# A change to a kernel

A Trainium2 kernel in raw Bass. Each change is traced through the code before it is run; then its result is given, and at the end why.

## The inputs

From the reference program:

~~~python
kernel_name = 'mk_seq_preln_d1_jaxref_r8_d3a063'
~~~

The reference program's inputs, by name, type and shape:

~~~text
L0_attn_hidden_states: float32 [16, 256, 128]
L0_attn_attn_norm_w: float32 [128]
L0_attn_Wq: float32 [128, 64]
L0_attn_Wk: float32 [128, 64]
L0_attn_Wv: float32 [128, 128]
L0_attn_Wg: float32 [128, 128]
L0_attn_Wgk1: float32 [128, 16]
L0_attn_Wgk2: float32 [16, 64]
L0_attn_bgk2: float32 [64]
L0_attn_gnorm_w: float32 [32]
L0_attn_Wo: float32 [128, 128]
L0_attn_mlp_norm_w: float32 [128]
L0_attn_W_gate: float32 [128, 352]
L0_attn_W_up: float32 [128, 352]
L0_attn_W_down: float32 [352, 128]
L0_ffn_ew: float32 [6, 3]
L0_ffn_act_w: float32 [6]
L0_ffn_We: float32 [20, 128, 128]
L0_ffn_be: float32 [20, 128]
L0_ffn_Wq: float32 [6, 128, 128]
L0_ffn_Wk: float32 [6, 128, 128]
L0_ffn_Wv: float32 [6, 128, 128]
L0_ffn_Wo: float32 [6, 128, 128]
L0_ffn_ln_g: float32 [128]
L0_ffn_ln_b: float32 [128]
~~~

## The kernel

This version passes the check below. Parts that the changes do not touch are left out, as marked.

~~~python
from contextlib import ExitStack
import numpy as np
import concourse.bass as bass
from concourse import mybir
ALU = mybir.AluOpType
ACT = mybir.ActivationFunctionType
AX_X = mybir.AxisListType.X
F32 = mybir.dt.float32
F32R = mybir.dt.float32r
BF16 = mybir.dt.bfloat16
U32 = mybir.dt.uint32
P = 128
D = 128
BATCH, T = 16, 256
# ... lines 15 to 23 left out
TPI = 4
# ... lines 25 to 28 left out
H, DH = 8, 16
# ... lines 30 to 36 left out
JH = H // 2
HALF = P // 2
# ... lines 39 to 41 left out
MCOLS = 2 * MROW * JH
# ... lines 43 to 47 left out
IN, OUT = 3, 7
EARLY = 3
# ... lines 50 to 59 left out
GRAPH = graph()
LOGS = "natural_log_exp_and_others"
# ... lines 62 to 85 left out
def build(nc, a, consts, out):
    ds = bass.ds
    with ExitStack() as ctx:
# ... lines 89 to 92 left out
        bank = [ctx.enter_context(nc.psum_tensor(f"bank{n}", [P, 512], F32)) for n in range(8)]
        def quads(n):
            return bank[n][:, :].rearrange("p (t d) -> p t d", t=4)
# ... lines 96 to 129 left out
        mst = [sb(f"mst{n}", [P, JH, T], BF16) for n in range(2)]
        ones = sb("ones", [P, P], BF16)
# ... lines 132 to 224 left out
        def names(text):
            return {n: sem(n) for n in text.split()}
        def chain(name, events):
            one, events = sem(name), events.split()
            return {e: Event(one, k + 1, len(events)) for k, e in enumerate(events)}
        L = names("x_first x_half x_in const_in wa_in gk_in wo_in mlp_in cols_in nodew_in scal_in ln_in")
        S = names("wa_ok we_t we_c fold_ps fold_ok be_c "
                  "bias_w wz_ok am0 eps_ok one_ok ones_ok heads_ok scaled_ok prep_d")
        A = names("xn_ok h_ok hT_ps hT_ok z_ps b_ps eb_ok qkp_ps qke_ok qbd_ok "
                  "v_ps v_ok g_ps eg_ok sg_ok keT_ps keT_ok kv_ps am_ok "
# ... lines 235 to 269 left out
        class Step:
            def __init__(self, n):
# ... lines 272 to 274 left out
                self.last = self.c == NODES - 1
# ... lines 276 to 282 left out
        def node_slots(body):
            for t in range(EARLY, STEPS + W_AT):
                body(*stages(t))
        def stages(t):
            return (t, *(at_slot(t, n) for n in (0, S_AT, M_AT, X_AT, D_AT, Z_AT, W_AT)))
# ... lines 288 to 317 left out
        def final_scale(eng, w):
# ... lines 319 to 321 left out
            eng.tensor_tensor(fyn, fyn, lng[:, 0:1, :].to_broadcast([P, KT, D]), ALU.mult).then_inc(B["fg_ok"].sem, 1)
            eng.wait_ge(B["fg_ok"].sem, B["fg_ok"].at(f))
            eng.tensor_tensor(fyn, fyn, lng[:, 1:2, :].to_broadcast([P, KT, D]), ALU.add).then_inc(B["fb_ok"].sem, 1)
# ... lines 325 to 328 left out
        def _(sp):
# ... lines 330 to 347 left out
            def stack(a):
# ... lines 349 to 351 left out
                for blk, (k, q) in enumerate(((K_HI, Q_HI), (K_HI, Q_LO), (K_LO, Q_HI))):
# ... lines 353 to 356 left out
                    for s in range(2):
                        to = HALF * s + DH * blk
                        sp.dma_start(st[r][to:to + DH, :, :].bitcast(F32),
                                     hl[a.n % 2][HALF * s:HALF * s + HALF, k:q + 1:q - k, :].bitcast(F32))\
                            .then_inc(stacked[r], 16)
            def maxima_rows(m):
# ... lines 363 to 365 left out
                else:
                    sp.wait_ge(S["ones_ok"], 3)
                sp.wait_ge(B["mt_ok"], m.n + 1)
                for s in range(2):
                    of = s * MROW * JH
                    sp.dma_start(mst[m.n % 2][HALF * s:HALF * s + MROW, :, :], mrows[m.n % 2][of:of + MROW * JH, :]).then_inc(m_in[m.n % 2], 16)
            def phase(t, a, s, m, x, d, z, w):
                if m is not None:
                    maxima_rows(m)
                if a is not None:
                    stack(a)
            for t in range(EARLY):
                phase(*stages(t))
            node_slots(phase)
# ... lines 380 to 383 left out
        def _(pool):
            pool.memset(ones[:, :], 1.0).then_inc(S["ones_ok"], 1)
            for n in range(2):
                pool.memset(mst[n][:, :, :], 0.0).then_inc(S["ones_ok"], 1)
            pool.dma_start(scal[:, 0:18], a["L0_ffn_ew"].rearrange("a b -> (a b)").partition_broadcast(P)).then_inc(L["scal_in"], 16)
            pool.dma_start(scal[:, 18:24], a["L0_ffn_act_w"].partition_broadcast(P)).then_inc(L["scal_in"], 16)
            pool.dma_start(lng[:, 0, :], a["L0_ffn_ln_g"].partition_broadcast(P)).then_inc(L["ln_in"], 16)
            pool.dma_start(lng[:, 1, :], a["L0_ffn_ln_b"].partition_broadcast(P)).then_inc(L["ln_in"], 16)
            pool.memset(eps_col[:, :], RMS_EPS).then_inc(S["eps_ok"], 1)
            pool.memset(one_col[:, :], 1.0).then_inc(S["one_ok"], 1)
            pool.memset(am, 0.0).then_inc(S["am0"], 1)
            pool.wait_ge(L["const_in"], 16)
            pool.tensor_copy(identb[:, :], ident).then_inc(S["ones_ok"], 1)
            def first(f, i, k, j):
                if k is not None:
                    pool.wait_ge(A["sg_ok"], k + 1)
                    pool.wait_ge(A["sq_ok"].sem, A["sq_ok"].at(k))
                    pool.tensor_tensor(osb, osb, sg, ALU.mult).then_inc(A["t1_ok"], 1)
                if i is not None:
                    if k is not None:
# ... lines 404 to 409 stand in the diff
                if k is not None:
                    tiles = xall[:, ds(TPI * k, TPI), :]
                    pool.tensor_tensor(tiles, x2, tiles, ALU.add).then_inc(A["res_ok"], 1)
            def split(a):
                to = hl[a.n % 2]
                old = at_slot(a.n, 2)
                if old is not None:
                    pool.wait_ge(stacked[old.n % STACKS], 96 * old.uses(STACKS))
                pool.wait_ge(B["qk_ok"], a.n + 1)
                pool.tensor_tensor(to[:, 0::2, :], qk[a.n % 2], one_col[:, :].unsqueeze(2).to_broadcast([P, 2, T]), ALU.mult)\
                    .then_inc(B["hi_ok"], 1)
                pool.wait_ge(B["hi_ok"], a.n + 1)
                pool.tensor_tensor(to[:, 1::2, :], qk[a.n % 2], to[:, 0::2, :].bitcast(F32), ALU.subtract)\
                    .then_inc(B["lo_ok"], 1)
            def split_maxima(m):
                old = at_slot(m.n, 2)
                if old is not None:
                    pool.wait_ge(B["mt_ps"], old.n + 1)
                pool.wait_ge(B["max_ok"], m.n * UNITS + UNITS)
                flat = mx[m.n % 2].rearrange("p (t s j) -> p t s j", t=KT, s=2)
                rest = mrest.rearrange("p (t s j) -> p t s j", t=KT, s=2)
                hi, mid, low = (mxp[m.n % 2][:, :, :, i, :] for i in range(MROW))
                one = one_col[:, :].unsqueeze(2).unsqueeze(3).to_broadcast([P, KT, 2, JH])
# ... lines 433 to 439 left out
            def stack_heads():
# ... lines 441 to 447 left out
                for c in range(NODES):
                    pool.tensor_tensor(w_res[:, c, :], we_raw[:, GRAPH[c]["e"][0], :], scal[:, 3 * c:3 * c + 1].to_broadcast([P, D]), ALU.mult)
                    n = pool.tensor_tensor(w_out[:, c, :], wo_raw[:, c, :], scal[:, 18 + c:19 + c].to_broadcast([P, D]), ALU.mult)
                n.then_inc(S["scaled_ok"], 1)
            def value_ones():
                pool.wait_ge(S["fold_ok"], NODES)
                pool.wait_ge(S["bias_ps"].sem, S["bias_ps"].at(0))
                for n in range(VALS):
                    v = vaug[n].rearrange("p k (h w) -> p k h w", w=VW)
                    pool.memset(v[:, :, :, DH + 1:], 0.0)
                    pool.memset(v[:, :, :, DH:DH + 1], 1.0).then_inc(B["vones"], 1)
            pool.wait_ge(S["one_ok"], 1)
            slots(pool, first, {0: stack_heads, ITERS - 1: value_ones})
            def phase(t, a, s, m, x, d, z, w):
                if m is not None:
                    split_maxima(m)
                if w is not None and w.last and w.n < STEPS - 1:
                    final_scale(pool, w)
                    pool.wait_ge(B["out_ok"], w.f + 1)
                    pool.dma_start(out_d[w.f], xall[:, w.f * KT:w.f * KT + KT, :]).then_inc(B["out_stored"], 16)
                here = z is not None and z.last and z.n < STEPS - 1
                if here:
                    final_norm(pool, z)
                    final_root(pool, z)
# ... lines 472 to 478 stand in the diff
        @block.scalar
        def _(act):
            act.dma_start(wgk1, a["L0_attn_Wgk1"]).then_inc(L["gk_in"], 16)
            act.dma_start(wgk2, a["L0_attn_Wgk2"]).then_inc(L["gk_in"], 16)
            act.dma_start(cols[:, 0:1], col(a["L0_attn_attn_norm_w"])).then_inc(L["cols_in"], 16)
            act.dma_start(bgk[:, :], a["L0_attn_bgk2"].partition_broadcast(P)).then_inc(L["gk_in"], 16)
            act.dma_start(cols[:, 1:2], col(a["L0_attn_mlp_norm_w"])).then_inc(L["cols_in"], 16)
            for h in range(GH):
                act.dma_start(cols[DV * h:DV * h + DV, 2:3], col(a["L0_attn_gnorm_w"])).then_inc(L["cols_in"], 16)
            act.preload_act_table_set(LOGS)
            act.wait_ge(S["gk1_t"].sem, S["gk1_t"].at(0))
            act.activation(wgk1T, bank[6][0:RANK, 0:P], ACT.Copy).then_inc(S["gk1_c"].sem, 1)
            def first(f, i, k, j):
                if i is not None:
                    act.wait_ge(A["qke_ok"], i + 1)
                    for h in range(GH):
                        n = act.activation(qbd[:, h, :], qe, ACT.Copy, scale=head_mask[:, h:h + 1])
# ... lines 496 to 516 stand in the diff
                if j is not None:
                    gate_tanh(j, 2)
                if k is not None:
                    act.wait_ge(A["nT_ps"], k + 1)
                    if j is not None:
                        act.wait_ge(A["up_ps"], j * MT + MT)
                    act.activation(nT, bank[5][:, :], ACT.Copy).then_inc(A["nT_ok"], 1)
                if f is not None:
                    act.wait_ge(A["hT_ps"], f + 1)
                    act.activation(hT, bank[5][:, :], ACT.Copy).then_inc(A["hT_ok"], 1)
                if f is None and i is None and k is not None:
                    phase(*stages(1))
                    return
                if i is not None or j is not None:
                    act.preload_act_table_set(LOGS)
                if f is None and i is None:
                    return
                if f is not None:
                    act.wait_ge(A["za_ok"].sem, A["za_ok"].at(f))
                    act.activation(za, za, ACT.Exp).then_inc(A["e_ok"].sem, 1)
# ... lines 537 to 556 left out
                if f is not None:
# ... lines 558 to 560 left out
                    act.activation(vsb, quads(4), ACT.Copy).then_inc(A["v_ok"], 1)
# ... lines 562 to 578 left out
            def gate_tanh(j, m):
                act.wait_ge(A["gate_ps"], j * MT + m + 1)
                if m == 2:
                    act.wait_ge(A["hid_ok"], j * MT + m - 1)
                act.activation(eg[0:MROWS[m], m % 2, :], bank[mlp_bank(m, j)][0:MROWS[m], :], ACT.Tanh, scale=0.5).then_inc(A["eg2_ok"], 1)
# ... lines 584 to 591 left out
            def exps(x, k):
                g, kt = unit(k)
                for e in range(2):
# ... lines 595 to 598 left out
                    to = probT[x.n % 2][:, kt * H:kt * H + H, :].rearrange("p (j s) q -> p j s q", s=2)[:, 2 * g:2 * g + 2, e, :]
                    act.activation(to, x_bank(x, k, e)[:, :].rearrange("p (j q) -> p j q", j=2), ACT.Exp).then_inc(B["exp_ok"], 1)
            def copy_node(z):
                act.wait_ge(B["node_ps"].sem, B["node_ps"].at(z.n))
                act.activation(node[:, z.lb, z.c, :], bank[OUT][:, T:2 * T], ACT.Identity, bias=bcol[:, z.c, 2:3])\
# ... lines 604 to 610 left out
            def copy_ctxT(d):
                act.wait_ge(B["ctxT_ps"].sem, B["ctxT_ps"].at(d.n))
                act.activation(ctxT, bank[OUT][:, 0:T], ACT.Copy).then_inc(B["ctxT_ok"].sem, 1)
# ... lines 614 to 620 left out
            def phase(t, a, s, m, x, d, z, w):
                if z is not None and not z.last:
                    copy_node(z)
                if x is not None:
                    exps(x, 0)
                if t - 2 in TAILS:
                    copy_xT(TAILS[t - 2], IN)
                if x is not None:
                    exps(x, 1)
                if t - 1 in TAILS:
                    inverse_root(ve3, rr3, TAILS[t - 1], "ve3_ok", "r3l", "r3a")
                if z is not None and z.last:
                    inverse_root(fve, fr, z.f, "fve_ok", "frl", "fra", B)
                if a is not None:
                    copy_qk(a)
                if x is not None:
                    exps(x, 2)
                if d is not None:
                    copy_ctxT(d)
                if m is not None:
                    copy_vals(m)
                if x is not None:
                    exps(x, 3)
                if z is not None and z.last:
                    final_rows(z)
            slots(act, first, {0: later_weights})
            act.preload_act_table_set(LOGS)
            node_slots(phase)
        @block.vector
        def _(dve):
            def scale_q(c):
                return scal[:, 3 * c:3 * c + 1]
            def first(f, i, k, j):
# ... lines 654 to 661 left out
                if k is not None:
                    dve.wait_ge(A["at_ps"].sem, A["at_ps"].at(k))
                    dve.wait_ge(A["xn_ok"], k + 1)
                    if j is not None:
                        dve.wait_ge(A["res_ok"], j + 1)
                    dve.tensor_tensor(x2, quads(5), xn, ALU.add).then_inc(A["x2_ok"].sem, 1)
                if isinstance(i, int) and i == 1:
                    scale_fold(4)
                    scale_fold(5)
                    biases()
                if f is not None:
                    if i is None:
                        dve.wait_ge(L["x_first"], 16)
                    elif isinstance(f, int) and f < ITERS // 2:
                        dve.wait_ge(L["x_half"], 16)
                    else:
                        dve.wait_ge(L["x_in"], 16)
                    for t in range(TPI):
                        n = dve.bn_stats(bst[:, t, :], xall[:, ds(TPI * f + t, 1), :])
                    n.then_inc(A["bn1"].sem, 1)
                    moments(bst, mv, sm, f, "bn1", "sm1", "sd1", "mv1")
# ... lines 683 to 692 stand in the diff
                    if i is not None:
                        dve.wait_ge(A["xn_ok"], i + 1)
                    dve.tensor_tensor(xs, rr[:, 0, :], ve[:, 1, :], ALU.mult).then_inc(A["xa_ok"], 1)
                    dve.wait_ge(A["xa_ok"], f + 1)
                    dve.tensor_tensor(xs, xs, rr[:, 1, :], ALU.mult)
                    for t in range(TPI):
                        n = dve.tensor_scalar(hh[:, t, :], xall[:, ds(TPI * f + t, 1), :].squeeze(1), mv[:, 0, t:t + 1], rr[:, 1, t:t + 1],
                                              ALU.subtract, ALU.mult)
                    n.then_inc(A["h_ok"], 1)
                    if i is None:
                        scale_first()
# ... lines 704 to 719 stand in the diff
                    dve.wait_ge(A["kv_ps"], 2 * i + 2)
                    for bb in range(BPI):
                        for c in range(3):
                            n = dve.scalar_tensor_tensor(kvs[:, bb, c, :], update(bb, c), ends(bb, c), state_mask, ALU.mult, ALU.mult)
                    n.then_inc(A["kvs_ok"].sem, 1)
                if j is not None:
                    silu_gate(j, 2)
                    times_up(j, 2)
                    if f is None and i is None and k is None:
                        maxes(stages(2)[2], 2)
                        maxes(stages(2)[2], 3)
                if i is not None:
                    for c, (got, did) in ((1, ("kvs_ok", "s2_ok")), (2, ("s2_ok", "s3_ok"))):
                        dve.wait_ge(A[got].sem, A[got].at(i))
                        for bb in range(BPI):
                            n = dve.scalar_tensor_tensor(kvs[:, bb, c, :], kvs[:, bb, c - 1, :], ends(bb, c), kvs[:, bb, c, :],
                                                         ALU.mult, ALU.add)
                        n.then_inc(A[did].sem, 1)
                    dve.wait_ge(A["eg_ok"], i + 1)
                    dve.scalar_tensor_tensor(sg, sg, 1.0, bank[0][:, :], ALU.add, ALU.mult).then_inc(A["sg_ok"], 1)
                if i is not None:
                    scores(i, 2)
                    scores(i, 3)
# ... lines 743 to 747 left out
                if f is not None:
                    dve.wait_ge(A["z_ps"], f + 1)
                    zps = bank[1][:, 0:TPI * QK].rearrange("p (t k) -> p t k", t=TPI)
                    dve.tensor_tensor(zb, zps, bgk[:, :].unsqueeze(1).to_broadcast([P, TPI, QK]), ALU.add).then_inc(A["zb_ok"].sem, 1)
# ... lines 752 to 782 left out
            def add_mlp(j):
# ... lines 784 to 786 left out
                dve.tensor_tensor(tiles, quads(mlp_bank(6, j)), tiles, ALU.add).then_inc(A["x1_ok"], 1)
# ... lines 788 to 804 left out
            def silu_gate(j, m):
                n = MROWS[m]
                dve.wait_ge(A["eg2_ok"], j * MT + m + 1)
                dve.scalar_tensor_tensor(eg[0:n, m % 2, :], eg[0:n, m % 2, :], 1.0, bank[mlp_bank(m, j)][0:n, :], ALU.add, ALU.mult)\
                    .then_inc(A["si_ok"], 1)
            def times_up(j, m):
                n = MROWS[m]
                dve.wait_ge(A["up_ps"], j * MT + m + 1)
                dve.wait_ge(A["si_ok"], j * MT + m + 1)
                dve.tensor_tensor(hid[0:n, m, :], bank[mlp_bank(MT + m, j)][0:n, :], eg[0:n, m % 2, :], ALU.mult).then_inc(A["hid_ok"], 1)
            def scores(i, t):
                dve.wait_ge(S["am0"], 1)
                dve.wait_ge(a_ps[t], i + 1)
                dve.copy_predicated(am[:, t, :], causal, bank[[4, 2][t % 2]][:, :]).then_inc(A["am_ok"], 1)
# ... lines 819 to 843 left out
            def biases():
# ... lines 845 to 853 left out
                dve.tensor_tensor(bcol[:, :, 2:3], bank[6][:, 64:64 + NODES].unsqueeze(2), scal[:, 18:24].unsqueeze(2), ALU.mult)\
# ... lines 855 to 859 left out
                dve.tensor_copy(nb5w, bcol[:, NODES - 1, 2:3].to_broadcast([P, D])).then_inc(S["nb_b"].sem, 1)
# ... lines 861 to 863 left out
            def maxes(s, k):
                qt, g = unit(k)
                for e in range(2):
                    dve.wait_ge(B["s_ps"], s.n * UNITS + 2 * k + e + 1)
                    old = at_slot(s.n, 2)
                    if old is not None and k == 0 and e == 0:
                        dve.wait_ge(B["mlo_ok"], old.n + 1)
                    to = (qt * 2 + e) * JH + 2 * g
                    dve.tensor_reduce(mx[s.n % 2][:, to:to + 2], s_bank(s, k, e)[:, :].rearrange("p (j k) -> p j k", j=2), AX_X, ALU.max,
                                      negate=True).then_inc(B["max_ok"], 1)
            def copy_raw(d):
# ... lines 875 to 877 left out
                dve.tensor_copy(raw, bank[OUT][:, :]).then_inc(B["raw_ok"].sem, 1)
# ... lines 879 to 883 left out
                dve.tensor_copy(mrows[m.n % 2][:, :], bank[IN][0:MCOLS, 0:P].bitcast(BF16)).then_inc(B["mt_ok"], 1)
            def normalise(d):
                dve.wait_ge(B["rawT_ps"].sem, B["rawT_ps"].at(d.n))
                t = bank[OUT][:, :].rearrange("p (a w) -> p a w", w=VW)
# ... lines 888 to 891 left out
                dve.tensor_tensor(ctxc.rearrange("p t (h d) -> p (t h) d", h=H), t[:, :, 0:DH],
                                  rec.unsqueeze(2).to_broadcast([P, KT * H, DH]), ALU.mult).then_inc(B["ctxc_ok"].sem, 1)
            def final_sum(z):
# ... lines 895 to 897 left out
                dve.tensor_tensor(fy[z.f % 2], bank[OUT][:, T:2 * T].rearrange("p (t d) -> p t d", t=KT),
                                  nb5[:, :].unsqueeze(1).to_broadcast([P, KT, D]), ALU.add).then_inc(B["fin_read"].sem, 1)
# ... lines 900 to 910 left out
            def phase(t, a, s, m, x, d, z, w):
                if z is not None and z.last:
                    final_sum(z)
                if s is not None:
                    maxes(s, 0)
                if z is not None and z.last:
                    final_stats(z)
                    if z.n == STEPS - 1:
                        final_norm(dve, z)
                        final_root(dve, z)
                if w is not None and w.n == STEPS - 1:
                    dve.wait_ge(L["ln_in"], 32)
                    final_scale(dve, w)
                if m is not None:
                    copy_rows(m)
                if d is not None:
                    copy_raw(d)
                if s is not None:
                    maxes(s, 1)
                if d is not None:
                    normalise(d)
                if s is not None:
                    maxes(s, 2)
                    maxes(s, 3)
                if t in TAILS:
                    x1_stats(TAILS[t])
                    x1_moments(TAILS[t])
                if t - 1 in TAILS:
                    x1_norm(TAILS[t - 1])
            slots(dve, first, {0: scale_weights, 2: last_bias})
            node_slots(phase)
        @block.tensor
# ... lines 943 to 952 stand in the diff
            pe.transpose(bank[6][0:RANK, 0:P], wgk1, ident).then_inc(S["gk1_t"].sem, 1)
            pe.wait_ge(S["gk1_c"].sem, S["gk1_c"].at(0))
            mm(bank[6][:, 128:128 + QK], wgk1T, wgk2).then_inc(S["gk_ps"].sem, 1)
            warm(8)
            def first(f, i, k, j):
                if j is not None:
                    pe.wait_ge(A["nT_ok"], j + 1)
                    gate(j, 0)
                if k is not None:
                    if isinstance(k, int) and k == 0:
                        pe.wait_ge(S["bias_c"].sem, S["bias_c"].at(0))
                    pe.wait_ge(A["u_ok"].sem, A["u_ok"].at(k))
                    for t in range(TPI):
                        n = mm(bank[5][:, t * P:(t + 1) * P], uu[:, t * P:(t + 1) * P], wo[:, :])
                    n.then_inc(A["at_ps"].sem, 1)
                    if f is None and i is None:
                        project_qk(stages(0)[1])
                if i is not None:
                    if isinstance(i, int) and i == 0:
                        warm(6)
# ... lines 973 to 975 left out
                    mm(bank[0][:, :], wa[:, 2 * QK + D:], hT).then_inc(A["g_ps"], 1)
# ... lines 977 to 983 left out
                if isinstance(i, int) and i == 0:
                    warm(6)
                if isinstance(i, int) and i == 1:
                    fold_products(4)
                    fold_products(5)
                    for c in range(NODES):
                        n = mm(bank[6][:, 64 + c:65 + c], wo_raw[:, c, :], bprod[:, c, 2:3])
                    n.then_inc(S["bo_ps"].sem, 1)
                    pe.wait_ge(S["fold_ok"], 5)
                if i is not None:
                    pe.wait_ge(L["const_in"], 16)
                    pe.wait_ge(A["keT_ok"], i + 1)
                    pe.wait_ge(A["v_ok"], i + 1)
                    for odd in range(2):
                        r = CHUNK * odd
                        for bb in range(BPI):
                            for c in range(odd, 3, 2):
                                t = bb * KT + c // 2
                                n = mm(update(bb, c), keT[r:r + CHUNK, t, :], vsb[r:r + CHUNK, t, :])
                        n.then_inc(A["kv_ps"], 1)
                    pe.wait_ge(A["qbd_ok"], i + 1)
                    for t in range(2):
                        heads_scores(i, t)
                    if isinstance(i, int) and i == 0:
                        warm(4)
                    if isinstance(i, int) and i == 1:
                        pe.wait_ge(S["fold_ok"], NODES)
# ... lines 1011 to 1024 stand in the diff
                    up(j, 2)
# ... lines 1026 to 1035 stand in the diff
                        pe.wait_ge(A["nT_ok"], k + 1)
                    for t in range(TPI):
# ... lines 1038 to 1047 stand in the diff
                    if isinstance(f, int) and f in (0, 1, 2):
                        warm(3)
                    pe.wait_ge(A["hT_ok"], f + 1)
                    if i is not None:
                        pe.wait_ge(A["kvs_ok"].sem, A["kvs_ok"].at(i))
                    if i is None:
                        pe.wait_ge(S["wz_ok"], 1)
                    for t in range(TPI):
                        n = mm(bank[1][:, t * QK:(t + 1) * QK], hT[:, t * P:(t + 1) * P], wz[:, :])
                    n.then_inc(A["z_ps"], 1)
                if i is not None:
                    pe.wait_ge(A["sg_ok"], i + 1)
                    pe.wait_ge(A["s3_ok"].sem, A["s3_ok"].at(i))
                    for t in range(TPI):
                        pe.wait_ge(A["am_ok"], TPI * i + t + 1)
                        for h in range(GH):
                            mm(bank[0][DV * h:DV * h + DV, t * P:(t + 1) * P], vsb[:, t, DV * h:DV * h + DV],
                               am[:, t, h * P:(h + 1) * P], stop=False, skip=True)
                        for cc in range(2):
                            c = 2 * (t % KT) + cc
                            if c > 0:
                                at = t * P + cc * CHUNK
                                n = mm(bank[0][:, at:at + CHUNK], kvs[:, t // KT, c - 1, :], qe[:, at:at + CHUNK],
                                       start=False, skip=True)
                    n.then_inc(A["o_ps"].sem, 1)
                if f is not None:
                    if isinstance(f, int) and f in (1, 2):
                        warm(3)
                    if i is None:
                        pe.wait_ge(S["wa_ok"], 1)
                    mm(bank[2][:, :], wa[:, 0:2 * QK], hT).then_inc(A["qkp_ps"], 1)
                    for t in range(TPI):
                        n = mm(bank[4][:, t * P:(t + 1) * P], hT[:, t * P:(t + 1) * P], wa[:, 2 * QK:2 * QK + D])
                    n.then_inc(A["v_ps"], 1)
                if isinstance(i, int) and i == 0:
                    pe.wait_ge(L["nodew_in"], 16 * 6)
                    pe.transpose(bank[6][:, 3 * D:3 * D + EDGES], be_rows, ident[0:EDGES, 0:EDGES])
# ... lines 1085 to 1090 stand in the diff
                if f is not None:
                    pe.wait_ge(A["gl_ok"].sem, A["gl_ok"].at(f))
# ... lines 1093 to 1098 stand in the diff
                pe.wait_ge(A["n_ok"], k + 1)
                for t in range(TPI):
                    n = pe.transpose(bank[5][:, t * P:(t + 1) * P], nn[:, t, :], ident)
                n.then_inc(A["nT_ps"], 1)
            def mlp_out(j):
                pe.wait_ge(A["si_ok"], j * MT + MT)
                for m in range(MT):
                    if m == MT - 1:
                        pe.wait_ge(A["hid_ok"], j * MT + MT)
                    for t in range(TPI):
                        n = mm(bank[mlp_bank(6, j)][:, t * P:(t + 1) * P], hid[0:MROWS[m], m, t * P:(t + 1) * P], wd[0:MROWS[m], m, :],
                               start=(m == 0 and t == 0), stop=(m == MT - 1), skip=True)
                n.then_inc(A["y_ps"], 1)
            def transpose_x1(j, to):
                pe.wait_ge(A["xn2_ok"], j + 1)
                for t in range(TPI):
                    n = pe.transpose(bank[to][:, t * P:(t + 1) * P], x1n[:, t, :], ident)
                n.then_inc(A["xT_ps"], 1)
            def source(s, n):
                return xT[:, s.f * T:s.f * T + T] if n < 0 else node[:, s.lb, n, :]
            def project_qk(a):
# ... lines 1120 to 1131 left out
                mm(bank[IN][:, 0:T], w_fold[:, a.c, 1, :], source(a, g[1]))
                mm(bank[IN][:, T:2 * T], w_fold[:, a.c, 0, :], source(a, g[0])).then_inc(B["qk_ps"], 1)
            def project_v(m, a):
# ... lines 1135 to 1139 left out
                for kt in range(KT):
                    k = mm(bank[IN][:, kt * P:(kt + 1) * P], source(m, GRAPH[m.c]["src"][2])[:, kt * P:(kt + 1) * P], w_fold[:, m.c, 2, :])
                k.then_inc(B["v_ps2"], 1)
            def heads_scores(i, t):
                mm(bank[[4, 2][t % 2]][:, :].rearrange("p (h c) -> p h c", h=GH), ke[:, t * P:(t + 1) * P],
                   qbd[:, :, t * P:(t + 1) * P]).then_inc(a_ps[t], 1)
            def gate(j, m):
                mm(bank[mlp_bank(m, j)][0:MROWS[m], :], wgu[:, 0, m * P:m * P + MROWS[m]], nT).then_inc(A["gate_ps"], 1)
            def up(j, m):
                mm(bank[mlp_bank(MT + m, j)][0:MROWS[m], :], wgu[:, 1, m * P:m * P + MROWS[m]], nT).then_inc(A["up_ps"], 1)
# ... lines 1150 to 1157 left out
            def fold_products(c):
# ... lines 1159 to 1161 left out
                for j in range(3):
                    k = mm(bank[fold_bank(c)][:, j * D:(j + 1) * D], weT[:, c % 2, j * D:(j + 1) * D], stacked_heads(j, c))
                k.then_inc(S["fold_ps"], 1)
            def fold_weights():
                pe.wait_ge(S["be_c"], 1)
                pe.wait_ge(A["msl_ok"].sem, A["msl_ok"].at(0))
                for b, nodes in enumerate(((0, 1), (2,), (3, 4), (5,))):
                    fold_products(b)
                    fold_transposes(b + 2)
                    for c in nodes:
                        for j in range(3):
                            e = GRAPH[c]["e"][j]
                            k = mm(bank[5][:, 3 * c + j:3 * c + j + 1], stacked_heads(j, c), beT[:, e:e + 1])
# ... lines 1175 to 1177 left out
            def last_bias():
                pe.wait_ge(S["nb_b"].sem, S["nb_b"].at(0))
                mm(bank[6][:, 256:256 + D], nb5w, ident).then_inc(S["nb_ps"].sem, 1)
                pe.wait_ge(S["prep_d"], 1)
            def scores(s, k):
                qt, g = unit(k)
                r = s.n % STACKS
                if k == 0:
                    pe.wait_ge(stacked[r], 96 * s.uses(STACKS))
                for e in range(2):
                    before = s.n * UNITS + 2 * k + e - len(S_RING)
                    if before >= 0:
                        pe.wait_ge(B["max_ok"], before + 1)
                for n in range(2):
                    for e in range(2):
                        rows, j = slice(HALF * e, HALF * e + KROWS), 2 * g + n
                        i = mm(s_bank(s, k, e)[:, n * T:n * T + T], st[r][rows, j, T + qt * P:T + qt * P + P], st[r][rows, j, 0:T])
                        if n == 1:
                            i.then_inc(B["s_ps"], 1)
            def weights(x, k):
# ... lines 1198 to 1203 left out
                for e in range(2):
# ... lines 1205 to 1208 left out
                    mm(x_bank(x, k, e)[:, :].rearrange("p (j q) -> p j q", j=2), ones[rows, :], mst[x.n % 2][rows, 2 * g:2 * g + 2, :], stop=False, skip=True)
                for n in range(2):
                    for e in range(2):
                        rows, j = slice(HALF * e, HALF * e + KROWS), 2 * g + n
                        i = mm(x_bank(x, k, e)[:, n * T:n * T + T], st[r][rows, j, kt * P:kt * P + P], st[r][rows, j, T:2 * T],
# ... lines 1214 to 1216 left out
            def transpose_maxima(m):
# ... lines 1218 to 1222 left out
                to = bank[IN][0:MCOLS, 0:P].bitcast(BF16)
                for qt in range(KT):
                    k = pe.transpose(to[:, qt * P:qt * P + P], mxp[m.n % 2][:, qt, :, :, :].rearrange("p s a j -> p (s a j)"), identb[:, :])
                k.then_inc(B["mt_ps"], 1)
            def pv(d):
                pe.wait_ge(B["exp_ok"], d.n * UNITS + UNITS)
                pe.wait_ge(B["vals_ok"], d.n + 1)
                if d.n > 0:
                    old = Step(d.n - 1)
                    if old.last:
# ... lines 1233 to 1235 left out
                for g in range(2):
                    for kt in range(KT):
                        for j in range(GCOL):
                            h = g * GCOL + j
                            k = mm(bank[OUT][32 * j:32 * j + 32, g * T:(g + 1) * T], vaug[d.n % VALS][:, kt, VW * h:VW * h + VW],
                                   probT[d.n % 2][:, kt * H + h, :], start=(kt == 0), stop=(kt == KT - 1), skip=True)
                k.then_inc(B["pv_ok"], 1)
            def transpose_raw(d):
                pe.wait_ge(B["raw_ok"].sem, B["raw_ok"].at(d.n))
                for qt in range(KT):
                    for g in range(2):
                        to = (qt * 2 + g) * P
                        k = pe.transpose(bank[OUT][:, to:to + P], raw[:, g * T + qt * P:g * T + (qt + 1) * P], ident)
                k.then_inc(B["rawT_ps"].sem, 1)
            def transpose_ctx(d):
                pe.wait_ge(B["ctxc_ok"].sem, B["ctxc_ok"].at(d.n))
                for qt in range(KT):
                    k = pe.transpose(bank[OUT][:, qt * P:(qt + 1) * P], ctxc[:, qt, :], ident)
                k.then_inc(B["ctxT_ps"].sem, 1)
            def project(d):
                to, prev = bank[OUT], source(d, GRAPH[d.c]["src"][0])
                pe.wait_ge(B["ctxT_ok"].sem, B["ctxT_ok"].at(d.n))
                if not d.last:
                    mm(to[:, T:2 * T], w_res[:, d.c, :], prev, stop=False)
                    mm(to[:, T:2 * T], w_out[:, d.c, :], ctxT, start=False).then_inc(B["node_ps"].sem, 1)
                else:
                    for t in range(KT):
                        r, o = slice(t * P, (t + 1) * P), slice(T + t * P, T + (t + 1) * P)
                        mm(to[:, o], prev[:, r], w_res[:, d.c, :], stop=False)
                        k = mm(to[:, o], ctxT[:, r], w_out[:, d.c, :], start=False)
                    k.then_inc(B["node_ps"].sem, 1)
            def phase(t, a, s, m, x, d, z, w):
                def burst(k):
                    if s is not None:
                        scores(s, k)
                    if x is not None:
                        weights(x, k)
                burst(0)
                if t - 2 in TAILS:
                    pe.wait_ge(B["vals_ok"], m.n)
                    transpose_x1(TAILS[t - 2], IN)
                if d is not None:
                    pv(d)
                if t - 2 in TAILS:
                    pe.wait_ge(A["xT_ok"], TAILS[t - 2] + 1)
# ... lines 1281 to 1291 stand in the diff
                    project_v(m, a)
                burst(3)
                if d is not None:
                    project(d)
            slots(pe, first, {0: fold_weights, 1: folded, 2: last_bias})
            pe.wait_ge(S["ones_ok"], 4)
            node_slots(phase)
_INS = ['L0_attn_hidden_states', 'L0_attn_attn_norm_w', 'L0_attn_Wq', 'L0_attn_Wk', 'L0_attn_Wv', 'L0_attn_Wg', 'L0_attn_Wgk1',
        'L0_attn_Wgk2', 'L0_attn_bgk2', 'L0_attn_gnorm_w', 'L0_attn_Wo', 'L0_attn_mlp_norm_w', 'L0_attn_W_gate', 'L0_attn_W_up',
        'L0_attn_W_down', 'L0_ffn_ew', 'L0_ffn_act_w', 'L0_ffn_We', 'L0_ffn_be', 'L0_ffn_Wq', 'L0_ffn_Wk', 'L0_ffn_Wv',
        'L0_ffn_Wo', 'L0_ffn_ln_g', 'L0_ffn_ln_b']
def kernel(**inputs):
    import concourse.bacc as _bacc
    from concourse.bass_utils import run_bass_kernel_spmd as _run
    nc = _bacc.Bacc("TRN2", target_bir_lowering=False, num_devices=1)
    arrays, aps = {}, {}
    for name in _INS:
        v = np.ascontiguousarray(inputs[name])
        arrays[f"in_{name}"] = v
        aps[name] = nc.dram_tensor(f"in_{name}", v.shape, mybir.dt.from_np(v.dtype), kind="ExternalInput").ap()
# ... lines 1312 to 1317 left out
~~~

## The check

Each version is built for the chip and then run in the instruction-level simulator with its race detector on. The run must end, and the outputs must be finite and agree with the reference within bounds. A version can fail by a data race, a semaphore race, a deadlock, NaN or inf, wrong values, a read of memory that it has not written, or a refusal by the build. The simulator fills memory that was never written with NaN and refuses most reads of bytes that still belong to an earlier tile.

## Change 1, to the kernel above

~~~diff
--- before.py
+++ after.py
@@ -404,6 +404,8 @@
                         pool.wait_ge(A["x2_ok"].sem, A["x2_ok"].at(k))
                     pool.wait_ge(A["h_ok"], i + 1)
                     pool.tensor_tensor(xn, hh, xs.unsqueeze(2).to_broadcast([P, TPI, D]), ALU.mult).then_inc(A["xn_ok"], 1)
+                if f is None and i is None and k is not None:
+                    split(stages(0)[1])
                 if k is not None:
                     pool.wait_ge(A["rstd2_ok"].sem, A["rstd2_ok"].at(k))
                     pool.tensor_tensor(nn, x2, rr2.unsqueeze(2).to_broadcast([P, TPI, D]), ALU.mult).then_inc(A["n_ok"], 1)
@@ -472,7 +474,7 @@
                 if a is not None:
                     split(a)
             pool.wait_ge(L["ln_in"], 32)
-            for t in range(EARLY):
+            for t in range(1, EARLY):
                 phase(*stages(t))
             node_slots(phase)
             pool.wait_ge(B["out_stored"], 16 * (BATCH - 1))
@@ -496,21 +498,27 @@
                     n.then_inc(A["qbd_ok"], 1)
                     act.wait_ge(A["keT_ps"], i + 1)
                     act.activation(keT, bank[2][:, 0:TPI * QK].rearrange("p (t k) -> p t k", t=TPI), ACT.Copy).then_inc(A["keT_ok"], 1)
+                draining = f is None and i is None
+                if draining:
+                    gate_tanh(j, 0)
+                    if k is not None:
+                        phase(*stages(0))
+                    gate_tanh(j, 1)
+                    if k is None:
+                        phase(*stages(2))
                 if k is not None:
                     act.wait_ge(A["x2_ok"].sem, A["x2_ok"].at(k))
                     for t in range(TPI):
                         n = act.activation(nn[:, t, :], x2[:, t, :], ACT.Square, accum_out=ss[:, t:t + 1])
                     n.then_inc(A["ss_ok"].sem, 1)
+                    if draining:
+                        act.preload_act_table_set(LOGS)
                     inverse_root(ve2, rr2, k, "ve2_ok", "r2l", "r2a")
-                    if f is None and i is None:
-                        phase(*stages(0))
                 if f is not None:
                     inverse_root(ve, rr, f, "ve_ok", "rl", "ra")
-                if j is not None:
+                if j is not None and not draining:
                     gate_tanh(j, 0)
                     gate_tanh(j, 1)
-                    if f is None and i is None and k is None:
-                        phase(*stages(2))
                 if i is not None:
                     act.wait_ge(A["g_ps"], i + 1)
                     act.activation(sg, bank[0][:, :], ACT.Tanh, scale=0.5).then_inc(A["eg_ok"], 1)
@@ -683,10 +691,26 @@
                     dve.wait_ge(A["mv1"].sem, A["mv1"].at(f))
                     dve.tensor_scalar(ve[:, 0, :], mv[:, 1, :], LN_EPS, None, ALU.add)
                     dve.tensor_scalar(ve[:, 1, :], mv[:, 1, :], 1.0 + RMS_EPS, RMS_EPS * LN_EPS, ALU.mult, ALU.add).then_inc(A["ve_ok"].sem, 1)
+                draining = f is None and i is None
+                if draining:
+                    silu_gate(j, 0)
+                    silu_gate(j, 1)
+                    if k is None:
+                        maxes(stages(2)[2], 0)
+                    times_up(j, 0)
+                    times_up(j, 1)
+                    if k is None:
+                        maxes(stages(2)[2], 1)
                 if k is not None:
                     dve.wait_ge(A["ss_ok"].sem, A["ss_ok"].at(k))
                     dve.tensor_scalar(ve2, ss, 1.0 / D, RMS_EPS, ALU.mult, ALU.add).then_inc(A["ve2_ok"].sem, 1)
                     newton(dve, ve2, rr2, rt2, k, "r2a", "r2b", "r2c", "rstd2_ok")
+                if i is not None:
+                    scores(i, 0)
+                    scores(i, 1)
+                if j is not None and not draining:
+                    silu_gate(j, 0)
+                    silu_gate(j, 1)
                 if f is not None:
                     newton(dve, ve, rr, rt, f, "ra", "rb", "rc", "rstd1_ok")
                     dve.wait_ge(A["rstd1_ok"].sem, A["rstd1_ok"].at(f))
@@ -704,16 +728,7 @@
                 if isinstance(i, int) and i == 0:
                     dve.wait_ge(L["wo_in"], 16)
                     dve.tensor_scalar(wo[:, :], wo[:, :], cols[:, 2:3], 0.5, ALU.mult, ALU.mult)
-                if j is not None:
-                    silu_gate(j, 0)
-                    silu_gate(j, 1)
-                    if f is None and i is None and k is None:
-                        maxes(stages(2)[2], 0)
-                        maxes(stages(2)[2], 1)
-                if i is not None:
-                    scores(i, 0)
-                    scores(i, 1)
-                if j is not None:
+                if j is not None and not draining:
                     times_up(j, 0)
                     times_up(j, 1)
                 if i is not None:
@@ -943,10 +958,10 @@
         def _(pe):
             def mm(o, w, x, start=True, stop=True, skip=False):
                 return pe.matmul(o, w, x, start=start, stop=stop, skip_group_check=skip)
-            def warm(n):
+            def warm(n, to=7):
                 pe.wait_ge(S["ones_ok"], 2)
                 for _ in range(n):
-                    mm(bank[7][:, :].rearrange("p (j q) -> p j q", j=2), ones[:, :], mst[0][:, 0:2, :])
+                    mm(bank[to][:, :].rearrange("p (j q) -> p j q", j=2), ones[:, :], mst[0][:, 0:2, :])
             warm(16)
             pe.wait_ge(L["const_in"], 16)
             pe.wait_ge(L["gk_in"], 48)
@@ -1011,14 +1026,20 @@
                         warm(4)
                 if k is not None and f is not None or i is not None and k is not None:
                     transpose_n(k)
+                if i is not None:
+                    for t in range(2, TPI):
+                        pe.wait_ge(A["am_ok"], TPI * i + t - 1)
+                        heads_scores(i, t)
                 if j is not None:
-                    if f is None and i is None and k is None:
+                    last = f is None and i is None and k is None
+                    if last:
                         scores(stages(2)[2], 0)
-                        scores(stages(2)[2], 1)
                         project_qk(stages(2)[1])
                     for m in range(2):
                         pe.wait_ge(A["si_ok"], j * MT + m + 1)
                         up(j, m)
+                    if last:
+                        scores(stages(2)[2], 1)
                     pe.wait_ge(A["hid_ok"], j * MT + 1)
                     gate(j, 2)
                     pe.wait_ge(A["hid_ok"], j * MT + 2)
@@ -1026,10 +1047,6 @@
                 if k is not None and f is None and i is None:
                     transpose_n(k)
                     project_qk(stages(1)[1])
-                if i is not None:
-                    for t in range(2, TPI):
-                        pe.wait_ge(A["am_ok"], TPI * i + t - 1)
-                        heads_scores(i, t)
                 if f is not None:
                     pe.wait_ge(A["h_ok"], f + 1)
                     if k is not None:
@@ -1038,10 +1055,11 @@
                         n = pe.transpose(bank[5][:, t * P:(t + 1) * P], hh[:, t, :], ident)
                     n.then_inc(A["hT_ps"], 1)
                 if j is not None:
-                    if f is None and i is None and k is None:
+                    if last:
                         scores(stages(2)[2], 2)
+                    mlp_out(j)
+                    if last:
                         scores(stages(2)[2], 3)
-                    mlp_out(j)
                     if f is None and i is None:
                         return
                 if f is not None:
@@ -1085,6 +1103,8 @@
                     pe.wait_ge(S["heads_ok"], 1)
                     fold_transposes(0)
                     fold_transposes(1)
+                if f is None and i is not None:
+                    warm(6, 3)
                 if i is not None:
                     pe.wait_ge(A["sq_ok"].sem, A["sq_ok"].at(i))
                     mm(bank[5][:, :], mean_dv, sq).then_inc(A["ms_ps"].sem, 1)
@@ -1093,6 +1113,8 @@
                     for t in range(TPI):
                         n = mm(bank[1][:, t * P:(t + 1) * P], gl[:, t, :], cum)
                     n.then_inc(A["b_ps"], 1)
+                if f is None and j is not None:
+                    warm(4, 3)
                 if j is not None:
                     transpose_x1(j, mlp_bank(7, j))
             def transpose_n(k):
@@ -1281,11 +1303,15 @@
                 if m is not None:
                     transpose_maxima(m)
                 burst(1)
+                if t in (EARLY, EARLY + 1):
+                    warm(2, OUT)
                 if a is not None:
                     project_qk(a)
                 if d is not None:
                     transpose_raw(d)
                 burst(2)
+                if t in (EARLY, EARLY + 1):
+                    warm(2, OUT)
                 if d is not None:
                     transpose_ctx(d)
                 if m is not None:
~~~

### Trace

1. The diff, in order:
- Pool: `split(stages(0)[1])` moves into `first` in the slot with only k and j; `hl[0]`, `hi_ok`, `lo_ok`. The early loop starts at 1.
- ACT: in the drain slots, `gate_tanh(j, 0)`, phase 0 or 2 and `gate_tanh(j, 1)` go ahead of the Square; a table preload is added; `eg`, `eg2_ok`.
- DVE: drain silu, `times_up` and `maxes` go ahead of `newton`; `scores(i, 0)` and `scores(i, 1)` go ahead of the f `newton`; `am`, `am_ok`, `si_ok`, `hid_ok`, `max_ok`.
- PE: `warm(n, to=7)` gets a bank argument; `heads_scores` for t=2,3 goes ahead of `up`; the drain `scores` move.
- PE: `warm(6, 3)` and `warm(4, 3)` on bank 3; `warm(2, OUT)` twice in phases t=3 and t=4, on bank 7, reading `ones` and `mst[0]`.

2. Pool split. Its condition `f is None and i is None and k is not None` holds in one slot. Does its wait `B["qk_ok"]` >= 1 close a cycle? ACT raises it in phase 0, after `gate_tanh(j, 0)`. PE issues `project_qk(stages(0)[1])` straight after `at_ps`, whose inputs come from Pool work ahead of the split (`t1_ok`). Pool's `nn` multiply, now after the split, is needed only later by `transpose_n(k)`. The printed waits close no cycle. `one_col` was awaited by `S["one_ok"]` before `slots`. The split still happens once for step 0, so `hi_ok` and `lo_ok` keep their counts.

3. ACT drain, slot k=7, j=6 if eight iterations run with one-slot lags. Could `gate_tanh(6, 0)` overwrite `eg[0]` while `times_up(5, 2)` reads it? PE's `mlp_out(5)` waits `hid_ok` >= 18 before PE reaches `gate(6, 0)`, and `gate_tanh` waits `gate_ps` >= 19. The chain `hid_ok`, PE, `gate_ps`, ACT orders the write. `eg[1]` follows from the same chain. `gate_tanh(j, 2)` keeps its own wait on `hid_ok`.

4. DVE drain with k=7. `x2` is issued first, so ACT's wait on `x2_ok` can be met. `silu_gate(6, 0)` and `silu_gate(6, 1)` need ACT's two tanhs, which precede its Square. `times_up` needs PE's `up`, which follows `project_qk`. Only then does DVE wait for `ss_ok`; ACT does not need `times_up` to produce it. No cycle appears.

5. Last drain slot, j=7. PE: `scores(s, 0)`, `project_qk`, up 0 and 1, `scores(s, 1)`, gate 2, up 2, `scores(s, 2)`, `mlp_out`, `scores(s, 3)`. DVE: silu 0 and 1, maxes 0, up-products 0 and 1, maxes 1, then silu 2, product 2, maxes 2 and 3. With a ring of 2 or of 4 banks each `max_ok` wait is met by an earlier DVE operation: for example `scores(s, 3)` on a ring of 4 needs 4, which maxes 0 and 1 give. `mlp_out` precedes `scores(s, 3)` and needs product 2, which DVE issues before maxes 2. This also runs through. The ring length itself is left out.

6. Ordinary slots. PE `heads_scores(i, 2)` waits `am_ok` >= 4i+1, raised by DVE `scores(i, 0)`, which waits `a_ps[0]` from `heads_scores(i, 0)`. Both precede `up(j)` and silu. At i=0 the wait is 1, at i=3 it is 13, at i=7 it is 29. `transpose_n(k)` needs `rstd2_ok`, and DVE still does that `newton` before `scores(i, 0)`. The bank 4 and bank 2 overwrites are guarded by `am_ok`. Nothing stops here.

7. `warm(6, 3)` and `warm(4, 3)`. Bank 3 is IN. `mlp_bank` is left out, so whether MLP data lives in bank 3 cannot be settled. These warms run before any node step writes a maxima row, so their read of `mst[0]` meets only the Pool zero fill, covered by `ones_ok` >= 2 in `warm`: the Pool first fills `ones`, then `mst[0]`.

8. `warm(2, OUT)`: the moving operand is `mst[0][:, 0:2, :]`, all 128 partitions, two head groups. Who else writes `mst[0]` in that period? SP's `maxima_rows(m)`: `sp.dma_start(mst[m.n % 2][HALF * s:HALF * s + MROW, :, :], ...)`. For m.n=0 that is `mst[0]`, partitions from 0 and from 64, all JH=4 columns. The bytes overlap the warm read.

9. Which slot holds m.n=0? `M_AT` is left out. `stages(2)[2]` is the first scored step, whose `maxes` finish in the slot t=2. `maxima_rows(m)` needs `mt_ok`, from DVE `copy_rows(m)`, and PE's `transpose_maxima(m)` occurs only in node phases, which begin at t=EARLY=3. So m.n=0 falls no earlier than 3, and the next stage after scores is naturally 3; 4 would also lie in `(EARLY, EARLY + 1)`.

10. Is the DMA ordered after the warm? Take m.n=0 at t=3. PE order: `burst(0)`, `transpose_maxima(m)` with `mt_ps`, `burst(1)`, `warm(2, OUT)`, `project_qk(a)`, `burst(2)`, `warm(2, OUT)`. DVE `copy_rows(m)` needs the transposes, not the warm, and gives `mt_ok`. SP's printed waits for an early m are `S["ones_ok"]` >= 3 and `B["mt_ok"]` >= 1. Both can be met after `transpose_maxima`, before either warm. The DMA may therefore write `mst[0]` while the warm matmuls read it.

11. Is the warm ordered after the DMA instead? The wait for arrival is on `m_in`, which belongs to `weights(x, k)`; `warm` waits only `S["ones_ok"]` >= 2, long satisfied. At t=3, with m.n=0 just entering, x cannot yet exist because it consumes this very row. `scores` in `burst(1)` and `burst(2)` wait `max_ok`, raised by DVE, which says nothing of SP's DMA. Neither direction is ordered. The Trainium skill's overview page calls unsynchronised concurrent access to the same memory a real hazard, since engines are independent unless a semaphore joins them.

12. Does t=4 add anything? If x.n=0 starts there, `weights` in `burst(0)` reads `mst[0]` legitimately, so the later warm is behind the arrival of the row, and m.n=1 writes `mst[1]`. Those warms close. If m.n=0 is at t=4 instead, step 10 repeats there.

13. Bank 7 in the same warms: `pv(d)` starts an OUT group, and a step that reaches d comes after x, hence likely t=5 or later; `D_AT` is left out. Whether `add_mlp(7)` still reads bank 7 at t=3 hangs on `mlp_bank`, also left out. Neither is needed for the finding.

14. Weighing: the reorderings of steps 2 to 6 show no deadlock. The fault met is the read of `mst[0]` by `warm(2, OUT)` against SP's first maxima DMA into the same bytes, with no wait in either direction. The warm result is thrown away, so values would not reveal it, but the race detector should. The forecast is a data race, resting on the unseen `M_AT` being 3 or 4.

Verdict before the run: it fails with a data race (chance of passing: 14 in 100).

### Result

The version failed with a data race.

~~~text
RaceCondition: Single-core race (core 0)
WRITE(mst0) without proper synchronization with prior op READ(mst0) which is PE instruction #839, but this WRITE is only synchronized with PE instructions through #833. The current op is SDMA packets on HWDGE queue of SP (qSPDynamicHW) engines 0,1,2 (#35 on engine 0).
Prior Instruction I-10784 :  PE Matmult out=[dt.float32@bank7_set:[[512, 128], [1, 512]]] in=[dt.bfloat16@mst0_set:[[1024, 128], [1, 512]], dt.bfloat16@ones_set:[[128, 128], [1, 128]]] start_tensor_calc=True stop_tensor_calc=True tile_size=(128, 128) tile_position=(0, 0) 
Current Instruction I-97 :  SP DMACopy wait:S[mt_ok]>=1 out=[dt.bfloat16@mst0_set:[[1024, 3], [256, 4], [1, 256]]] in=[dt.bfloat16@mrows0_set:[[256, 12], [1, 1], [1, 256]]] queue=qSPDynamicHW mode=Copy oob_is_err=True cce_op=AluOpType.bypass single_packet=False ant_dge_precooked=False  update:S[m_in0]+=16
~~~

## Trying a fix

Steps 10 and 11 found it: PE #839 is the moving read of `mst[0]` in `warm(2, OUT)`; SP's I-97, after `mt_ok` >= 1, follows PE only through #833. The repair supplies an operand never rewritten: `ones`, in `warm` itself, for every caller.

~~~diff
--- before.py
+++ after.py
@@ -961,6 +961,6 @@
             def warm(n, to=7):
                 pe.wait_ge(S["ones_ok"], 2)
-                for _ in range(n):
-                    mm(bank[to][:, :].rearrange("p (j q) -> p j q", j=2), ones[:, :], mst[0][:, 0:2, :])
+                for j in range(4 * n):
+                    mm(bank[to][:, j % 4 * P:j % 4 * P + P], ones[:, :], ones[:, :])
             warm(16)
             pe.wait_ge(L["const_in"], 16)
~~~

`ones` is filled once, before the first count of `ones_ok`, and no printed line writes it again, so no later DMA can meet a warm read. Four 128-column products cover the same 512 columns per warm. They leave 128 rather than 0, harmless if later users overwrite the bank. The hidden risk is a reader of bank 7 at t=3, such as `add_mlp`, whose `mlp_bank` is left out. Passing is likelier than not. Chance of passing: 77 in 100.

The patched version passed the check.

The run confirms that no race remains between the warms and the maxima rows; the patched version was not run on a chip. The patch cures the fault: the shared access is gone and every warm stays. It gives up one matmul of 512 columns for four of 128, so PE issues more instructions. The wait `pe.wait_ge(S["ones_ok"], 2)` still counts the fill of `mst[0]`, which `warm` no longer reads. The 0 named in the try holds only while `mst[0]` keeps its zero fill; an old warm that read arrived maxima rows would leave their sums.

## Why change 1 failed

The deciding rule follows from the code and the message: by itself, a wait at the end of a chain of events orders, on the engine where the chain starts, only the instructions up to the one that raised the first event. Before the change, the printed warms ran ahead of the node phases, so the transposes behind the row's DMA came after them in PE's own order.

On a chip the overlap can occur, since no wait orders the DMA against the warm; the skill's overview calls such unsynchronised access to one memory a hazard. However, the warm product is discarded and the matmul only reads `mst[0]`, so no output would likely change (not run).

The trace in hindsight. The forecast before the run was right, by the right cause. Steps 8 to 11 decided it, and they hold: the overlap, then the wait met before the warms, then no order the other way. Steps 9 and 12 left `M_AT` open; the message settles that a warm follows the transposes of m.n=0, though it does not name the slot. Steps 7 and 13 rested on the left-out `mlp_bank`, step 5 on the left-out ring length, step 3 on an assumed iteration count and lags. The patched version keeps the reorderings and the warms on bank 3 and OUT, so those doubts close for the check.

To carry over. When filler matmuls are added at a later point in a kernel, check whether another queue refills a buffer that they read: the wait that guards the refill may cover only instructions issued before the filler. The filler must then be ordered before the refill or after its arrival, or read a buffer that is not refilled.
